# Delta-rule attention, then linear attention, each followed by routed experts

A Trainium2 kernel in raw Bass, and a series of changes to it. Each change is traced through the code, then its result is given.

The kernel runs two layers over eight chunks of 64 steps: delta-rule attention with a mixture of experts, then linear attention with a second expert pass. TensorE does projections, transposes and expert matmuls into eight PSUM banks, and ScalarE does the activations. VectorE advances the delta state in sixteen blocks of four steps per chunk, while Pool forms the output products of those blocks in three groups. The products lie in two halves of `oq_mem`, which VectorE reduces into `o_p` before a DMA stores it. Each engine follows its own instruction stream, and counting semaphores such as `step`, `o_part` and `o_summed` order one engine's reads after another's writes.

## The inputs

The reference program's inputs, by name, type and shape:

~~~text
L0_attn_a_x: float32 [8, 512, 128]
L0_attn_a_Wq: float32 [128, 128]
L0_attn_a_Wk: float32 [128, 128]
L0_attn_a_Wv: float32 [128, 128]
L0_attn_a_Wb: float32 [16, 128]
L0_attn_a_Wo: float32 [128, 128]
L0_attn_a_conv_q: float32 [128, 4]
L0_attn_a_conv_k: float32 [128, 4]
L0_attn_a_conv_v: float32 [128, 4]
L0_attn_a_o_norm_w: float32 [8]
L0_attn_b_Wq: float32 [128, 128]
L0_attn_b_Wk: float32 [128, 128]
L0_attn_b_Wv: float32 [128, 128]
L0_attn_b_Wo: float32 [128, 128]
L0_attn_b_bo: float32 [128]
L0_ffn_Wg: float32 [128, 8]
L0_ffn_W1: float32 [8, 128, 256]
L0_ffn_W2: float32 [8, 256, 128]
~~~

## The kernel

This version passes the check below. Parts that the changes do not touch are left out, as marked.

~~~python
from contextlib import ExitStack
import concourse.bass as bass
from concourse import mybir
F32 = mybir.dt.float32
F32R = mybir.dt.float32r
ALU = mybir.AluOpType
ACT = mybir.ActivationFunctionType
AX_X = mybir.AxisListType.X
B, L, D = 8, 512, 128
H, HD = 16, 8
KC = 4
E, FF = 8, 256
EV = E // 2
CH = 64
NCH = L // CH
NT = B * CH
J = NT // 128
BS = 4
NB = CH // BS
O_GROUPS = ((0, 6), (6, 12), (12, NB))
PAIRS = BS * (BS - 1) // 2
FC = FF // 128
HV = HD + 1
NP = H // 2
LN_EPS, DELTA_EPS, LIN_EPS = 1e-5, 1e-6, 1e-5
QSCALE = float(HD) ** -0.5
def due(count):
    return not isinstance(count, int) or count > 0
def held(eng, count):
    return count if isinstance(count, int) else eng.snap(eng.to_reg(count))
def bc(ap, axis, n):
    ap = ap.unsqueeze(axis)
    shape = list(ap.shape)
    shape[axis] = n
    return ap.to_broadcast(shape)
def build(nc, d, out):
    with ExitStack() as ctx:
        def sb(name, shape, dtype=F32):
            return ctx.enter_context(nc.sbuf_tensor(name, shape, dtype))
        def sem(name):
            return ctx.enter_context(nc.semaphore(name))
# ... lines 42 to 154 left out
        bank = ctx.enter_context(nc.psum_tensor("bank", [128, 8, 512], F32))
        TB, QB, KB, MB, XB, ZB, YB = 0, 1, 2, 3, 4, 5, 7
        k_now = bank[:, TB, :].rearrange("p (d t) -> p d t", d=HD)
        nw = bank[:, YB, :].rearrange("p (d t) -> p d t", d=HD)
        def y_bank(e, wide):
            return YB if wide and e % 2 else XB
        s_qkv = nc.dram_tensor("s_qkv", [NCH, 3, B, D, CH], F32, kind="Internal").ap()
        s_beta = nc.dram_tensor("s_beta", [NCH, B, H, CH], F32, kind="Internal").ap()
        s_o = nc.dram_tensor("s_o", [B, H, HD, CH], F32, kind="Internal").ap()
        s_x = nc.dram_tensor("s_x", [NCH, 128, J * D], F32, kind="Internal").ap()
# ... lines 165 to 179 left out
        pre, kdot_ready, q_turned = sem("pre"), sem("kdot_ready"), sem("q_turned")
        taken, step, o_part = sem("taken"), sem("step"), sem("o_part")
        qk_products, qdot_plain, qdot_ready = sem("qk_products"), sem("qdot_plain"), sem("qdot_ready")
        oq_cleared, o_summed = sem("oq_cleared"), sem("o_summed")
        o_stored, o_loaded = sem("o_stored"), sem("o_loaded")
        o_squared, o_norms, o_log = sem("o_squared"), sem("o_norms"), sem("o_log")
# ... lines 186 to 189 left out
        xf_transposed, xfT_ready, xT_ready, xT_rest = sem("xf_transposed"), sem("xfT_ready"), sem("xT_ready"), sem("xT_rest")
        routed, route, lsub_ready = sem("routed"), sem("route"), sem("lsub_ready")
        pexp_ready, gate_ready, gate_taken = sem("pexp_ready"), sem("gate_ready"), sem("gate_taken")
        z_ready, hid_ready, y_part = sem("z_ready"), sem("hid_ready"), sem("y_part")
# ... lines 194 to 196 left out
        xb_loaded, qk_projected, phi_low = sem("xb_loaded"), sem("qk_projected"), sem("phi_low")
        phi_exp, phi_ready, v_projected = sem("phi_exp"), sem("phi_ready"), sem("v_projected")
        v_ready, qbd_ready = sem("v_ready"), sem("qbd_ready")
        k_transposed, ktok_ready, scores = sem("k_transposed"), sem("ktok_ready"), sem("scores")
        att_ready, numer, den_ready = sem("att_ready"), sem("numer"), sem("den_ready")
        rden_ready, lin_ready = sem("rden_ready"), sem("lin_ready")
        state_parts, state_masked, state_ready = sem("state_parts"), sem("state_masked"), sem("state_ready")
        lin_transposed, linT_ready, lin_projected = sem("lin_transposed"), sem("linT_ready"), sem("lin_projected")
        x3_ready = sem("x3_ready")
        psum_inv = sem("psum_inv")
        WEIGHTS = [(ident[:], d["ident"]), (wqkv[:], d["wqkv"]), (wtap[:, 0:3 * KC], d["conv"]), (wtap[:, 3 * KC], d["wbeta"]),
                   (ones_block[:], d["ones_block"]),
                   (w1, d["w1"]), (wo_a[:], d["wo_a"]), (onorm[:], d["onorm"]), (wg[:], d["wg"]),
                   (lower[:], d["lower"]), (w2[:], d["w2"]), (causal[:], d["causal"]),
                   (state_mask[:], d["state_mask"]), (head_mask[:], d["head_mask"]), (wqk_b[:], d["wqk_b"]),
                   (wv_b[:], d["wv_b"]), (wo_b[:], d["wo_b"]), (bo_rows[:], d["bo_rows"])]
        PREP_W = 5
        POOL_ALL = 10
        TAKES = 4
        FIRST = [i * (BS - 1) - i * (i - 1) // 2 for i in range(BS)]
        PRE_OPS = 2 + (BS - 1) + 2 * (BS - 1)
        GROUP_OPS = BS + 5
        NG = len(O_GROUPS)
        ROUTE_OPS = 8
        def scaled_even(n):
            return EV * (n - NCH + 2)
        block = ctx.enter_context(nc.Block())
        @block.sync
        def _(sp):
            def load_x(c):
                taken = held(sp, J * c)
                sp.wait_ge(go, 1)
                if due(taken):
                    sp.wait_ge(xn_ready, taken)
                sp.dma_start(x_in[:].rearrange("p j d -> p (j d)"), d["x"][c]).then_inc(x_loaded, 16)
            def pairs_out(c):
                one, two, three = held(sp, c + 1), held(sp, 2 * (c + 1)), held(sp, 3 * (c + 1))
                sp.wait_ge(go, 1)
                sp.wait_ge(qk_ready, two)
                sp.wait_ge(silu_ready, three)
                sp.wait_ge(beta_ready, one)
                for z in range(3):
                    sp.dma_start(s_qkv[c, z].rearrange("b p t -> p b t"),
# ... lines 240 to 262 left out
            def heads_out(c):
                last, this, stored = held(sp, c), held(sp, NG * (c + 1)), held(sp, 16 * (c + 1))
                added_to = held(sp, EV * (c - 1) + 1)
                sp.wait_ge(go, 1)
                sp.wait_ge(o_summed, this)
                sp.dma_start(s_o.rearrange("b h m t -> (b h) (m t)"),
                             o_p[:].rearrange("p m t -> p (m t)")).then_inc(o_stored, 16)
# ... lines 270 to 279 left out
            def store_mid(c):
                this = held(sp, EV * (c + 1))
                sp.wait_ge(go, 1)
                sp.wait_ge(odd_added, this)
                sp.dma_start(s_x[c], x_odd[:].rearrange("p j d -> p (j d)")).then_inc(x2_stored, 16)
# ... lines 285 to 291 left out
            def store_out(c):
                this = held(sp, EV * (NCH + c + 1))
                sp.wait_ge(go, 1)
                sp.wait_ge(odd_added, this)
                sp.dma_start(out[c], x_odd[:].rearrange("p j d -> p (j d)")).then_inc(x2_stored, 16)
# ... lines 297 to 349 left out
        def _(pool):
# ... lines 351 to 358 left out
            nc.gpsimd.memset(v_bd[:].rearrange("p b n r e -> p (b n r e)"), 0.0).then_inc(pool_ready, 1)
            pool.wait_ge(pool_ready, 8)
            for par in range(2):
                nc.gpsimd.memset(v_bd[64 * par:64 * par + 64, :, :, par, HD], 1.0).then_inc(pool_ready, 1)
# ... lines 363 to 368 left out
            def delta_keys(c):
                base = PRE_OPS * c
                pool.wait_ge(kv_loaded, 16 * 3 * (c + 1))
                if due(c):
                    pool.wait_ge(taken, TAKES * c)
                tt(keys, pin[:, 0], bc(beta_p[:], 1, HD), ALU.mult).then_inc(pre, 1)
                pool.wait_ge(pre, base + 1)
                for i in range(BS - 1):
                    last = tt(kk[:, :, FIRST[i]:FIRST[i + 1]], by_step[:, 0:HD, i + 1:], bc(k_step[:, :, i], 2, BS - 1 - i),
# ... lines 378 to 380 left out
            def delta_solve(c):
                base = PRE_OPS * c + 2 + BS - 1
                pool.wait_ge(kdot_ready, c + 1)
                for i in range(BS - 1):
                    part = wv_part[:, :, 0:BS - 1 - i]
                    pool.wait_ge(pre, base + 2 * i)
                    tt(part, bc(by_step[:, :, i], 2, BS - 1 - i), bc(kdot[:, FIRST[i]:FIRST[i + 1]], 1, 2 * HD), ALU.mult
                       ).then_inc(pre, 1)
                    pool.wait_ge(pre, base + 2 * i + 1)
                    tt(by_step[:, :, i + 1:], by_step[:, :, i + 1:], part, ALU.subtract).then_inc(pre, 1)
            def delta_queries(c):
                pool.wait_ge(q_loaded, 16 * (c + 1))
                pool.wait_ge(kv_loaded, 16 * 3 * (c + 1))
                if due(c):
                    pool.wait_ge(qdot_plain, c)
                tt(qk[:, :, 0], q_step[:, :, 0], k_step[:, :, 0], ALU.mult).then_inc(qk_products, 1)
                tt(qk[:, :, 1:3], bc(q_step[:, :, 1], 2, 2), k_step[:, :, 2:4], ALU.mult).then_inc(qk_products, 1)
                tt(qk[:, :, 3], q_step[:, :, 2], k_step[:, :, 3], ALU.mult).then_inc(qk_products, 1)
            def delta_outputs(c, g):
                first, end = O_GROUPS[g]
                n, at = slice(first, end), GROUP_OPS * (NG * c + g)
                oq = oq_mem[:, oq_size * (g % 2):oq_size * (g % 2) + (end - first) * BS * HD * (HD + 1)].rearrange(
                    "p (n j m d) -> p n j m d", j=BS, m=HD, d=HD + 1)
                later = later_u[:, :, 0:end - first]
                last_use = NG * c + (0, -1, 1)[g]
                if due(last_use):
                    pool.wait_ge(o_summed, last_use)
                pool.wait_ge(qdot_ready, 2 * (c + 1))
                pool.wait_ge(q_turned, c + 1)
                pool.wait_ge(step, 4 * (NB * c + end))
                if due(at):
                    pool.wait_ge(o_part, at)
                for i in range(2):
                    tt(later[:, i], u[:, n, :, 2 + i], bc(qdot[:, 1 + i, n], 2, HD), ALU.mult).then_inc(o_part, 1)
                for j in range(BS):
                    s_at = hist[:, first + (j > 0):end + (j > 0), :, :, BS]
                    tt(oq[:, :, j, :, 0:HD], s_at, bc(turned[:, n, j], 2, HD), ALU.mult
                       ).then_inc(o_part, 1)
                for j, k in ((0, 0), (2, 3)):
                    tt(oq[:, :, j, :, HD], u[:, n, :, k], bc(qdot[:, k, n], 2, HD), ALU.mult).then_inc(o_part, 1)
                pool.wait_ge(o_part, at + 2)
                tt(oq[:, :, 1, :, HD], later[:, 0], later[:, 1], ALU.add).then_inc(o_part, 1)
            def moe_add(n, e):
                pool.wait_ge(odd_scaled, EV * n + e // 2 + 1)
                if e > 3:
                    pool.wait_ge(odd_added, EV * n + e // 2 - 1)
                tt(x_odd[:], x_odd[:], y_odd[:], ALU.add).then_inc(odd_added, 1)
            def moe_finish(n):
                moe_add(n, E - 1)
                pool.wait_ge(odd_added, EV * n + EV - 1)
                pool.wait_ge(added, EV * (n + 1))
                tt(x_odd[:], x_odd[:], x2[:], ALU.add).then_inc(odd_added, 1)
            def step1(i, ahead=True, moe=True):
                if ahead:
                    delta_keys(i + 1)
                if not moe:
                    delta_outputs(i, 0)
                if ahead:
                    delta_solve(i + 1)
                if moe:
                    delta_outputs(i, 0)
                    moe_add(i - 2, 3)
                if ahead:
                    delta_queries(i + 1)
                delta_outputs(i, 1)
                if moe:
                    moe_add(i - 2, 5)
                    moe_finish(i - 2)
                delta_outputs(i, 2)
            delta_keys(0)
            delta_solve(0)
            delta_queries(0)
            pool.wait_ge(w1_split, 2)
            for g in range(2):
                column = oq_mem[:, oq_size * g:oq_size * (g + 1)].rearrange("p (n j m d) -> p n j m d", j=BS, m=HD, d=HD + 1)
                nc.gpsimd.memset(column[:, :, BS - 1, :, HD], 0.0).then_inc(oq_cleared, 1)
            step1(0, moe=False)
            step1(1, moe=False)
            with pool.Fori(2, NCH - 1) as i:
                step1(i)
            step1(NCH - 1, ahead=False)
            with pool.Fori(NCH - 2, 2 * NCH) as n:
                moe_add(n, 3)
                moe_add(n, 5)
                moe_finish(n)
        @block.scalar
        def _(act):
# ... lines 468 to 493 left out
            def lin_rstd(c):
                act.wait_ge(mv_ready, J * (c + 1))
                nc.scalar.activation(rstd[:], mv[:, :, 1], ACT.Ln, bias=eps_ln[:]).then_inc(rstd_log, 1)
                act.wait_ge(rstd_log, NCH + c + 1)
                nc.scalar.activation(rstd[:], rstd[:], ACT.Exp, scale=-0.5).then_inc(rstd_ready, 1)
            def delta_turn(c):
                act.wait_ge(q_loaded, 16 * (c + 1))
                if due(c):
                    act.wait_ge(o_part, NG * GROUP_OPS * c)
                nc.scalar.copy(q_t[:].rearrange("p t d -> p d t"), q_p[:]).then_inc(q_turned, 1)
            def prep_xnT(c, first=False, tb=KB):
# ... lines 505 to 521 left out
            def prep_beta(c):
                act.wait_ge(projected, 4 * c + 4)
                if due(16 * 4 * c):
                    act.wait_ge(qkv_stored, 16 * 4 * c)
                nc.scalar.activation(beta_T[:], bank[0:H, KB, :], ACT.Exp, scale=-1.0).then_inc(beta_exp, 1)
                act.wait_ge(beta_exp, c + 1)
                nc.scalar.activation(beta_T[:], beta_T[:], ACT.Ln, bias=one_col[0:H]).then_inc(beta_log, 1)
                act.wait_ge(beta_log, c + 1)
                nc.scalar.activation(beta_T[:], beta_T[:], ACT.Exp, scale=-1.0).then_inc(beta_ready, 1)
            def prep_square(c):
                act.wait_ge(silu_ready, 3 * c + 2)
                nc.scalar.activation(sq, qkv[:, 0:2], ACT.Square).then_inc(squared, 1)
# ... lines 534 to 540 left out
            def out_square(c):
                act.wait_ge(o_loaded, 16 * (c + 1))
                nc.scalar.activation(osq[:], o_T[:], ACT.Square).then_inc(o_squared, 1)
            def out_norm(c):
                act.wait_ge(o_norms, c + 1)
                nc.scalar.activation(orn[:], bank[:, MB, :], ACT.Ln, bias=eps_on[:], scale=1.0 / HD).then_inc(o_log, 1)
                act.wait_ge(o_log, c + 1)
                nc.scalar.activation(bank[:, MB, :], orn[:], ACT.Exp, scale=-0.5).then_inc(o_rnorm, 1)
            def lin_rstdf(n):
                act.wait_ge(mvf_ready, J * (n - NCH + 1))
                nc.scalar.activation(rstdf[:], mvf[:, :, 1], ACT.Ln, bias=eps_ln[:]).then_inc(rstdf_log, 1)
                act.wait_ge(rstdf_log, n + 1)
                nc.scalar.activation(rstdf[:], rstdf[:], ACT.Exp, scale=-0.5).then_inc(rstdf_ready, 1)
# ... lines 554 to 558 left out
            def moe_exp(n):
                act.wait_ge(lsub_ready, n + 1)
                nc.scalar.activation(pexp[:].rearrange("p j e -> p (j e)"), lsub[:].rearrange("p j e -> p (j e)"),
                                     ACT.Exp).then_inc(pexp_ready, 1)
# ... lines 563 to 567 left out
            def moe_expert(n, e):
                if due(E * n + e - 1):
                    act.wait_ge(y_part, E * n + e - 1)
                for f in range(FC):
                    act.wait_ge(z_ready, FC * (E * n + e) + f + 1)
                    nc.scalar.activation(hid[:, e % 2, f], bank[:, ZB + f, :], ACT.Relu).then_inc(hid_ready, 1)
            def moe_xf(n):
# ... lines 575 to 577 left out
                norm_rows(x_r, xf, neg_meanf, square_sumf, rstdf, n, meanf_ready, xf_centred, xf_squared, rstdf_log,
                          rstdf_ready, xf_ready)
            def moe_scale(n, e, wide=True):
                act.wait_ge(y_part, E * n + e + 1)
                if e < 2:
# ... lines 583 to 595 left out
                last.then_inc((even_scaled, odd_scaled)[e % 2], 1)
            def step1(i, prep=True, out=True, moe=True, tail=True):
                c, o, n = i + 2, i - 1, i - 2
                if moe:
                    moe_expert(n, 0)
                    if tail:
                        moe_scale(n - 1, 7, wide=False)
                    moe_exp(n)
                    moe_expert(n, 1)
                if prep:
                    prep_xn(c)
                if moe:
                    moe_expert(n, 2)
                if prep:
                    prep_xnT(c)
                if moe:
                    moe_scale(n, 1, wide=False)
                if out:
                    out_square(o)
                delta_turn(i)
                if moe:
                    moe_expert(n, 3)
                if out:
                    out_norm(o)
                if prep:
                    prep_sigmoid(c, 0)
                if moe:
                    moe_expert(n, 4)
                    moe_scale(n, 3, wide=False)
                if prep:
                    prep_sigmoid(c, 1)
                if moe:
                    moe_expert(n, 5)
                if out:
                    moe_xf(o)
                if moe:
                    moe_expert(n, 6)
                    moe_scale(n, 5, wide=False)
                if prep:
                    prep_sigmoid(c, 2)
                if out:
                    moe_xfT(o)
                    moe_split(o)
                if prep:
                    prep_square(c)
                    prep_beta(c)
                if moe:
                    moe_expert(n, 7)
                if prep:
                    prep_norm(c)
# ... lines 646 to 650 left out
            def lin_exp(c):
                act.wait_ge(phi_low, c + 1)
                nc.scalar.activation(phi_min[:], phi_min[:], ACT.Exp).then_inc(phi_exp, 1)
# ... lines 654 to 661 left out
            def lin_ktok(c):
                for half in range(2):
                    act.wait_ge(k_transposed, 2 * c + half + 1)
                    if half == 0:
                        if due(c):
                            act.wait_ge(state_parts, c)
                    nc.scalar.copy(k_tok[:, 4 * half:4 * half + 4], bank[:, (MB, TB)[half], :].rearrange(
                        "p (b f) -> p b f", b=4)).then_inc(ktok_ready, 1)
            def lin_outT(c):
                act.wait_ge(lin_transposed, c + 1)
                nc.scalar.copy(linT, bank[:, MB, :]).then_inc(linT_ready, 1)
# ... lines 673 to 773 left out
        def _(pe):
            def prep_transpose(c, tb=KB):
                pe.wait_ge(xn_ready, J * (c + 1))
                if due(c):
                    pe.wait_ge(xnT_ready, c)
                if tb == KB:
                    pe.wait_ge(qk_ready, 2 * c)
                for j in range(J):
                    last = nc.tensor.transpose(bank[:, tb, 128 * j:128 * j + 128], xn[:, j], ident[:])
                last.then_inc(xn_transposed, 1)
            def split_matmul(out_bank, terms):
# ... lines 785 to 788 left out
                return last
            def prep_project(c, z):
                if z == 0:
                    pe.wait_ge(xnT_ready, c + 1)
                    pe.wait_ge(xnT_rest, c + 1)
                if z < 2:
                    if due(c):
                        pe.wait_ge(qk_ready, 2 * c)
                else:
                    pe.wait_ge(silu_ready, 3 * c + 1)
                split_matmul(bank[:, (QB, KB, QB)[z], :],
                             [(KC * z + k, slice(k, k + CH)) for k in range(KC)]).then_inc(projected, 1)
            def prep_beta(c):
                pe.wait_ge(silu_ready, 3 * c + 2)
                split_matmul(bank[:, KB, :], [(3 * KC, slice(KC - 1, KC - 1 + CH))]).then_inc(projected, 1)
            def prep_norms(c):
                pe.wait_ge(squared, c + 1)
                pe.wait_ge(silu_ready, 3 * c + 3)
                pe.wait_ge(beta_exp, c + 1)
                for z in range(2):
                    last = nc.tensor.matmul(bank[:, QB + z, :], ones_block[:], sq[:, z], start=True, stop=True)
                last.then_inc(norms, 1)
            def out_norms(c):
                pe.wait_ge(o_squared, c + 1)
                if due(c):
                    pe.wait_ge(routed, c)
                if due(c):
                    pe.wait_ge(lsub_ready, c)
                nc.tensor.matmul(bank[:, MB, :], ones_block[:], osq[:], start=True, stop=True).then_inc(o_norms, 1)
            def out_project(c):
                pe.wait_ge(on_ready, c + 1)
                for j in range(J):
                    last = nc.tensor.matmul(bank[:, MB, 128 * j:128 * j + 128], on[:, 128 * j:128 * j + 128], wo_n[:],
                                            start=True, stop=True)
                last.then_inc(o_projected, 1)
            def moe_transpose(n):
                pe.wait_ge(xf_ready, J * (n + 1))
                for j in range(J):
                    last = nc.tensor.transpose(bank[:, MB, 128 * j:128 * j + 128], xf[:, j], ident[:])
                last.then_inc(xf_transposed, 1)
            def moe_route(n):
                pe.wait_ge(xfT_ready, n + 1)
                for j in range(J):
                    last = nc.tensor.matmul(bank[:, MB, E * j:E * j + E], xfT[:, 128 * j:128 * j + 128], wg[:],
                                            start=True, stop=True)
                last.then_inc(routed, 1)
            def moe_up(n, e):
                if e == 0:
                    pe.wait_ge(xT_ready, n + 1)
                    pe.wait_ge(xT_rest, n + 1)
                for f in range(FC):
                    if due(FC * (E * n + e - 1) + f + 1):
                        pe.wait_ge(hid_ready, FC * (E * n + e - 1) + f + 1)
                    part = slice(128 * f, 128 * f + 128)
                    nc.tensor.matmul(bank[:, ZB + f, :], w1_h[:, e, part], xT_h[:], start=True, stop=False)
                    nc.tensor.matmul(bank[:, ZB + f, :], w1_h[:, e, part], xT_l[:], start=False, stop=False)
                    nc.tensor.matmul(bank[:, ZB + f, :], w1_l[:, e, part], xT_h[:], start=False, stop=True
                                     ).then_inc(z_ready, 1)
            def moe_down(n, e, wide=True, first=False):
                pe.wait_ge(hid_ready, FC * (E * n + e + 1))
                if e % 2 == 0 and wide and not first:
                    pe.wait_ge(even_scaled, scaled_even(n) + e // 2)
                elif e % 2 == 0:
                    if due(EV * n + e // 2):
                        pe.wait_ge(odd_scaled, EV * n + e // 2)
                elif not wide:
                    pe.wait_ge(added, EV * n + e // 2 + 1)
                elif first:
                    pe.wait_ge(step, 4 * NB * NCH)
                elif due(EV * n + e // 2):
                    pe.wait_ge(odd_scaled, EV * n + e // 2)
                for j in range(J):
                    tokens = slice(128 * j, 128 * j + 128)
                    for f in range(FC):
                        last = nc.tensor.matmul(bank[:, y_bank(e, wide), tokens], hid[:, e % 2, f, tokens], w2[:, e, f],
                                                start=(f == 0), stop=(f == FC - 1))
                last.then_inc(y_part, 1)
            def moe_expert(n, e, wide=True, first=False):
                moe_up(n, e)
                if e >= 1:
                    moe_down(n, e - 1, wide, first and e <= 2)
            def step1(i, prep=True, out=True, moe=True):
                c, o, n = i + 2, i - 1, i - 2
                for e in range(3):
                    if moe:
                        moe_expert(n, e, wide=False)
                if prep:
                    prep_transpose(c)
                if out:
                    out_norms(o)
                if moe:
                    moe_expert(n, 3, wide=False)
                if prep:
                    prep_project(c, 0)
                if moe:
                    moe_expert(n, 4, wide=False)
                if out:
                    out_project(o)
                if prep:
                    prep_project(c, 1)
                if moe:
                    moe_expert(n, 5, wide=False)
                if prep:
                    prep_project(c, 2)
                if moe:
                    moe_up(n, 6)
                if out:
                    moe_transpose(o)
                if moe:
                    moe_down(n, 5, wide=False)
                if prep:
                    prep_beta(c)
                if moe:
                    moe_expert(n, 7, wide=False)
                if out:
                    moe_route(o)
                if prep:
                    prep_norms(c)
                if moe:
                    moe_down(n, E - 1, wide=False)
            pe.wait_ge(prep_loaded, 16 * PREP_W)
            pe.wait_ge(pool_ready, POOL_ALL)
            pe.wait_ge(taps_split, 2)
            prep_transpose(0, tb=TB)
            for z in range(3):
                prep_project(0, z)
            prep_beta(0)
            prep_transpose(1, tb=TB)
            prep_norms(0)
            for z in range(3):
                prep_project(1, z)
            prep_beta(1)
            prep_norms(1)
            pe.wait_ge(w_loaded, 16 * (len(WEIGHTS) - PREP_W))
            pe.wait_ge(w1_split, 2)
            pe.wait_ge(taps_ready, 1)
            step1(0, out=False, moe=False)
            step1(1, moe=False)
            step1(2)
            with pe.Fori(3, NCH - 2) as i:
                step1(i)
            for i in range(NCH - 2, NCH):
                step1(i, prep=False)
            def lin_project(c):
                pe.wait_ge(xnT_ready, NCH + c + 1)
                if due(3 * c):
                    pe.wait_ge(state_masked, 3 * c)
                for z in range(2):
                    last = nc.tensor.matmul(bank[:, QB + z, :], wqk_b[:, z], linT, start=True, stop=True)
                last.then_inc(qk_projected, 1)
                for b in range(B):
                    for par in range(2):
                        last = nc.tensor.matmul(bank[64 * par:64 * par + 64, TB, 64 * b:64 * b + 64],
                                                linT[:, CH * b:CH * b + CH], wv_b[:, par], start=True, stop=True)
                last.then_inc(v_projected, 1)
            def lin_ktok(c):
                pe.wait_ge(phi_ready, 3 * c + 2)
                pe.wait_ge(lsub_ready, NCH + c)
                for half in range(2):
                    if half == 1:
                        pe.wait_ge(v_ready, 2 * (c + 1))
                    for q in range(4):
                        b = 4 * half + q
                        last = nc.tensor.transpose(bank[:, (MB, TB)[half], 128 * q:128 * q + 128],
                                                   phi_k[:, b].rearrange("p r t -> p (r t)"), ident[:])
                    last.then_inc(k_transposed, 1)
            def lin_scores(c, j):
                if j == 0:
                    taken = held(pe, c + 1)
                    pe.wait_ge(go, 1)
                    pe.wait_ge(qbd_ready, taken)
                else:
                    read = held(pe, J * c + j)
                    pe.wait_ge(go, 1)
                    pe.wait_ge(att_ready, read)
                for p in range(2):
                    b = 2 * j + p
                    for par in range(2):
                        for r in range(2):
                            h = slice(64 * r, 64 * r + 64)
# ... lines 969 to 1013 left out
            def lin_pre(c):
                if due(c):
                    pe.wait_ge(state_masked, 3 * c)
                prep_transpose(NCH + c, tb=TB)
            def step2(i, lin=True, pre=True):
                n = NCH + i - 1
                moe_up(n, 0)
                moe_up(n, 1)
                if lin:
# ... lines 1023 to 1079 left out
        def _(dve):
# ... lines 1081 to 1090 left out
            def normed(dst, src, mvt, r, j, done):
                ts(dst[:, j], src[:, j], mvt[:, j, 0:1], r[:, j:j + 1], ALU.subtract, ALU.mult).then_inc(done, 1)
            def prep_xnT_rest(c, tb=KB):
                dve.wait_ge(xnT_ready, c + 1)
                tt(xnT_l[:, :, KC - 1:], bank[:, tb, :].rearrange("p (b t) -> p b t", b=B),
                   xnT_h[:, :, KC - 1:].bitcast(F32), ALU.subtract).then_inc(xnT_rest, 1)
# ... lines 1097 to 1102 left out
            def prep_qk(c):
                dve.wait_ge(norm_ready, c + 1)
                stt(qkv[:, 0], qkv[:, 0], QSCALE, bank[:, QB, :], ALU.mult, ALU.mult).then_inc(qk_ready, 1)
                tt(qkv[:, 1], qkv[:, 1], bank[:, KB, :], ALU.mult).then_inc(qk_ready, 1)
            def delta_take(c, first=False):
# ... lines 1108 to 1110 left out
                red(prod[:, :, :, HD].rearrange("p n m j -> p m n j"),
                    wv[:, HD:2 * HD].rearrange("p m (n j) -> p m n j", j=BS).unsqueeze(4), AX_X, ALU.add).then_inc(taken, 1)
                ts(nw, wv[:, 0:HD], -1.0, None, ALU.mult).then_inc(taken, 1)
                if first:
                    nc.vector.memset(hist[:, 0, :, :, BS], 0.0).then_inc(taken, 1)
                else:
                    dve.wait_ge(o_part, GROUP_OPS * (NG * (c - 1) + 1))
                    red(hist[:, 0, :, :, BS], hist[:, NB, :, :, BS].unsqueeze(3), AX_X, ALU.add).then_inc(taken, 1)
                nc.vector.tensor_copy(k_now, pin[:, 0]).then_inc(taken, 1)
                dve.wait_ge(taken, TAKES * (c + 1))
            def delta_products(c, n, first=False):
                t = slice(BS * n, BS * n + BS)
                for g, (begin, _) in enumerate(O_GROUPS):
                    if g and n == begin - 1 and not first:
                        dve.wait_ge(o_part, GROUP_OPS * (NG * (c - 1) + g + 1))
                if n:
                    dve.wait_ge(step, 4 * (NB * c + n))
                tt(prod[:, n, :, 0:HD], bc(hist[:, n, :, :, BS], 3, BS), bc(nw[:, :, t], 1, HD),
                   ALU.mult).then_inc(step, 1)
            def delta_u(c, n):
                dve.wait_ge(step, 4 * (NB * c + n) + 1)
                red(u[:, n], prod[:, n].rearrange("p m e j -> p m j e"), AX_X, ALU.add).then_inc(step, 1)
            def delta_outer(c, n):
                dve.wait_ge(step, 4 * (NB * c + n) + 2)
                tt(hist[:, n, :, :, 0:BS], bc(u[:, n], 2, HD), bc(k_now[:, :, BS * n:BS * n + BS], 1, HD), ALU.mult).then_inc(step, 1)
            def delta_state(c, n):
                dve.wait_ge(step, 4 * (NB * c + n) + 3)
                red(hist[:, n + 1, :, :, BS], hist[:, n], AX_X, ALU.add).then_inc(step, 1)
            def delta_kdot(c):
                dve.wait_ge(pre, PRE_OPS * c + BS)
                red(kdot[:], kk[:].rearrange("p d k n -> p k n d"), AX_X, ALU.add).then_inc(kdot_ready, 1)
            def delta_qdot(c):
                dve.wait_ge(qk_products, 3 * (c + 1))
                red(qdot[:, 0], qk[:, :, 0].rearrange("p d n -> p n d"), AX_X, ALU.add).then_inc(qdot_ready, 1)
                red(qdot[:, 1:], qk[:, :, 1:].rearrange("p d k n -> p k n d"), AX_X, ALU.add).then_inc(qdot_plain, 1)
            def delta_qdot_sign(c):
                dve.wait_ge(qdot_plain, c + 1)
                ts(qdot[:, 1:], qdot[:, 1:], -1.0, None, ALU.mult).then_inc(qdot_ready, 1)
            def delta_sum(c, g):
                first, end = O_GROUPS[g]
                dve.wait_ge(o_part, GROUP_OPS * (NG * c + g + 1))
                dve.wait_ge(oq_cleared, 2)
                if g == 0:
                    if due(c):
                        dve.wait_ge(o_stored, 16 * c)
                red(o_p[:, :, BS * first:BS * end].rearrange("p m t -> p t m"),
                    oq_mem[:, oq_size * (g % 2):oq_size * (g % 2) + (end - first) * BS * HD * (HD + 1)].rearrange(
                        "p (t m d) -> p t m d", m=HD, d=HD + 1), AX_X, ALU.add).then_inc(o_summed, 1)
            def out_on(c):
                dve.wait_ge(o_rnorm, c + 1)
                tt(on[:], o_T[:], bank[:, MB, :], ALU.mult).then_inc(on_ready, 1)
            def out_residual(c):
                dve.wait_ge(o_projected, c + 1)
                dve.wait_ge(xr_loaded, 16 * (c + 1))
                tt(x_r[:], x_r[:], bank[:, MB, :].rearrange("p (j d) -> p j d", j=J), ALU.add).then_inc(xr_ready, 1)
            def moe_xn(n, src, j):
                if j == 0:
                    dve.wait_ge(rstdf_ready, n + 1)
                    if due(n):
                        dve.wait_ge(xf_transposed, n)
                normed(xf, src, mvf, rstdf, j, xf_ready)
            def moe_logits(n):
                dve.wait_ge(routed, n + 1)
                lp = bank[:, MB, 0:J * E].rearrange("p (j e) -> p j e", j=J)
                nc.vector.tensor_copy(logit[:], lp).then_inc(route, 1)
                red(lmax[:], lp, AX_X, ALU.max).then_inc(route, 1)
            def moe_above(n):
                dve.wait_ge(route, ROUTE_OPS * n + 2)
                lp = bank[:, MB, 0:J * E].rearrange("p (j e) -> p j e", j=J)
                other, own = bc(logit[:], 2, E), bc(lp, 3, E)
                tt(above, other, own, ALU.is_gt).then_inc(route, 1)
                tt(same, other, own, ALU.is_equal).then_inc(route, 1)
                tt(lsub[:], lp, bc(lmax[:], 2, E), ALU.subtract).then_inc(lsub_ready, 1)
            def moe_ties(n):
                dve.wait_ge(route, ROUTE_OPS * n + 4)
                tt(same, same, bc(lower[:], 1, J), ALU.mult).then_inc(route, 1)
            def moe_ranks(n):
                dve.wait_ge(route, ROUTE_OPS * n + 5)
                red(rank[:], beaten[:].rearrange("p j e k f -> p j e (k f)"), AX_X, ALU.add).then_inc(route, 1)
            def moe_pick(n):
                dve.wait_ge(pexp_ready, n + 1)
                dve.wait_ge(route, ROUTE_OPS * n + 6)
                stt(pick[:], rank[:], 1.5, pexp[:], ALU.is_lt, ALU.mult).then_inc(route, 1)
            def moe_pick_sum(n):
                dve.wait_ge(route, ROUTE_OPS * n + 7)
                red(psum[:], pick[:], AX_X, ALU.add).then_inc(route, 1)
            def moe_pick_inverse(n):
                dve.wait_ge(route, ROUTE_OPS * n + 8)
                nc.vector.reciprocal(rsum[:], psum[:]).then_inc(psum_inv, 1)
            def moe_weights(n):
# ... lines 1201 to 1214 left out
            def moe_split(n):
                dve.wait_ge(xT_ready, n + 1)
                tt(xT_l[:], xfT[:], xT_h[:].bitcast(F32), ALU.subtract).then_inc(xT_rest, 1)
# ... lines 1218 to 1235 left out
            def moe_add(n, e, src=x2):
                dve.wait_ge(even_scaled, scaled_even(n) + e // 2 + 1)
                if e:
                    dve.wait_ge(added, EV * n + e // 2)
                elif due(EV * n):
                    dve.wait_ge(odd_added, EV * n)
                tt(x2[:], y_even[:], src if src is x3 else src[:], ALU.add).then_inc(added, 1)
            dve.wait_ge(prep_loaded, 16 * PREP_W)
            tt(wtap[:, 0:3 * KC].rearrange("p (z k) f -> p z k f", k=KC), bc(wqkv[:], 2, KC),
# ... lines 1245 to 1247 left out
            tt(wtap_l[:], wtap, wtap_h[:].bitcast(F32), ALU.subtract).then_inc(taps_split, 1)
            def between(i, blk, gap, prep, out, moe, ahead):
                c, o, n = i + 2, i - 1, i - 2
                at = (blk, gap)
# ... lines 1252 to 1283 left out
                if out:
# ... lines 1285 to 1298 left out
                    elif at == (15, 3):
                        moe_ties(o)
            def step1(i, prep=True, out=True, moe=True, ahead=True, first=False):
                delta_take(i, first)
                for blk in range(NB):
                    delta_products(i, blk, first)
                    between(i, blk, 0, prep, out, moe, ahead)
                    delta_u(i, blk)
                    between(i, blk, 1, prep, out, moe, ahead)
                    delta_outer(i, blk)
                    between(i, blk, 2, prep, out, moe, ahead)
                    delta_state(i, blk)
                    between(i, blk, 3, prep, out, moe, ahead)
# ... lines 1312 to 1332 left out
            def lin_pre(c):
                dve.wait_ge(xb_loaded, 16 * (c + 1))
                stats(x_b, bn6, mv, bn_done, mv_ready, c)
# ... lines 1336 to 1341 left out
            def lin_phi_low(c):
                dve.wait_ge(qk_projected, c + 1)
                ts(phi_min[:], bank[:, QB:QB + 2, :], 0.0, None, ALU.min).then_inc(phi_low, 1)
            def lin_phi(c):
                dve.wait_ge(phi_exp, c + 1)
                for r in range(2):
                    stt(phi_k[:, :, r], bank[:, KB, :].rearrange("p (b t) -> p b t", b=B), 0.0,
                        phi_min[:, 1].rearrange("p (b t) -> p b t", b=B), ALU.max, ALU.add).then_inc(phi_ready, 1)
                stt(phi_q, bank[:, QB, :], 0.0, phi_min[:, 0], ALU.max, ALU.add).then_inc(phi_ready, 1)
                dve.wait_ge(phi_ready, 3 * c + 3)
                for h in range(HD):
# ... lines 1353 to 1361 left out
            def lin_out(c, j):
                dve.wait_ge(numer, J * c + j + 1)
                src = bank[:, (TB, MB)[j % 2], 0:H * HV].rearrange("p (h e) -> p h e", h=H)
                ts(den[:, j], src[:, :, HD], LIN_EPS, None, ALU.add).then_inc(den_ready, 1)
                dve.wait_ge(den_ready, J * c + j + 1)
                nc.vector.reciprocal(rden[:, j], den[:, j]).then_inc(rden_ready, 1)
# ... lines 1368 to 1370 left out
            def lin_state(c):
# ... lines 1372 to 1377 left out
                dve.wait_ge(state_masked, 3 * (c + 1))
                tt(state[:], state[:], dstate, ALU.add).then_inc(state_ready, 1)
            def lin_residual(c):
                dve.wait_ge(lin_projected, c + 1)
                dve.wait_ge(kept, c + 1)
                if due(c):
                    dve.wait_ge(added, EV * (NCH + c - 1) + 1)
                tt(x3, x_keep[:], bank[:, MB, :].rearrange("p (j d) -> p j d", j=J), ALU.add).then_inc(x3_ready, 1)
                dve.wait_ge(x3_ready, c + 1)
                stats(x3, bn6f, mvf, bnf_done, mvf_ready, c)
            def lin_keep(c):
                if due(c):
                    dve.wait_ge(x3_ready, c)
                tt(x_keep[:], x_b[:], bc(bo_rows[:], 1, J), ALU.add).then_inc(kept, 1)
            def step2(i, lin=True, pre=True, src=x3):
                n = NCH + i - 1
# ... lines 1394 to 1458 left out
def kernel(**inputs):
# ... lines 1460 to 1462 left out
    def a(name):
        return np.asarray(inputs["L0_" + name])
    f = np.float32
    def rows(x):
        x = x.reshape(J, 2, NCH, CH, D).transpose(2, 1, 3, 0, 4)
        return np.ascontiguousarray(x.reshape(NCH, 128, J * D))
    p = np.arange(128)
    convs = np.stack([a("attn_a_conv_q").T, a("attn_a_conv_k").T, a("attn_a_conv_v").T])
    arrays = {
# ... lines 1472 to 1476 left out
        "onorm": np.tile(a("attn_a_o_norm_w"), H)[:, None],
# ... lines 1478 to 1493 left out
    d = {k: nc.dram_tensor("in_" + k, v.shape, mybir.dt.from_np(v.dtype), kind="ExternalInput").ap()
         for k, v in arrays.items()}
    out = nc.dram_tensor("out_x", (NCH, 128, J * D), F32, kind="ExternalOutput").ap()
# ... lines 1497 to 1501 left out
~~~

## The check

Each version is built for the chip and then run in the instruction-level simulator with its race detector on. The run must end, and the outputs must be finite and agree with the reference within bounds. A version can fail by a data race (a PSUM bank conflict among them), a semaphore race, a deadlock, NaN or inf, wrong values, a read of memory that it has not written, or a refusal by the build. The simulator fills memory that was never written with NaN and refuses most reads of bytes that still belong to an earlier tile.

## Change 1, to the kernel above

~~~diff
--- before.py
+++ after.py
@@ -215,7 +215,7 @@
         TAKES = 4
         FIRST = [i * (BS - 1) - i * (i - 1) // 2 for i in range(BS)]
         PRE_OPS = 2 + (BS - 1) + 2 * (BS - 1)
-        GROUP_OPS = BS + 5
+        GROUP_OPS = BS + 6
         NG = len(O_GROUPS)
         ROUTE_OPS = 8
         def scaled_even(n):
@@ -420,6 +420,9 @@
                     tt(oq[:, :, j, :, HD], u[:, n, :, k], bc(qdot[:, k, n], 2, HD), ALU.mult).then_inc(o_part, 1)
                 pool.wait_ge(o_part, at + 2)
                 tt(oq[:, :, 1, :, HD], later[:, 0], later[:, 1], ALU.add).then_inc(o_part, 1)
+                pool.wait_ge(o_part, at + 2 + BS)
+                rows = oq.rearrange("p n j m d -> p (n j m) d")
+                tt(rows[:, :, HD // 2:HD], rows[:, :, 0:HD // 2], rows[:, :, HD // 2:HD], ALU.add).then_inc(o_part, 1)
             def moe_add(n, e):
                 pool.wait_ge(odd_scaled, EV * n + e // 2 + 1)
                 if e > 3:
@@ -1155,7 +1158,7 @@
                         dve.wait_ge(o_stored, 16 * c)
                 red(o_p[:, :, BS * first:BS * end].rearrange("p m t -> p t m"),
                     oq_mem[:, oq_size * (g % 2):oq_size * (g % 2) + (end - first) * BS * HD * (HD + 1)].rearrange(
-                        "p (t m d) -> p t m d", m=HD, d=HD + 1), AX_X, ALU.add).then_inc(o_summed, 1)
+                        "p (t m d) -> p t m d", m=HD, d=HD + 1)[:, :, :, HD // 2:], AX_X, ALU.add).then_inc(o_summed, 1)
             def out_on(c):
                 dve.wait_ge(o_rnorm, c + 1)
                 tt(on[:], o_T[:], bank[:, MB, :], ALU.mult).then_inc(on_ready, 1)
~~~

The change adds to `delta_outputs` a Pool add that folds columns 0 to 3 of each `oq` row into columns 4 to 7, raises `GROUP_OPS` by one, and makes `delta_sum` reduce from column `HD // 2`. Two things are to be checked: whether the wait at `at + 2 + BS` covers every product the add reads, and whether every `o_part` threshold matches the increments made per group.

On Pool, a core takes its share of an instruction only after its share of the one before, and an instruction completes when all eight cores are done (the Trainium skill, GPSIMD Engine Reference). So `o_part` counts a group in program order: two `later` products, then four `tt(oq[:, :, j, :, 0:HD], ...)`. With `at` made by earlier groups, `at + 2 + BS` is `at + 6`, the last of those four. They write columns 0 to 7 of every row, all that the add reads. It writes columns 4 to 7 in place; column 8, filled by the other instructions, is untouched.

A group increments 2 + 4 + 2 + 1 + 1 = 10 times, and `GROUP_OPS` is 4 + 6 = 10. `delta_sum` waits for 10 * (3c + g + 1), so the fold is included. `at` is 10 * (3c + g), `delta_turn` waits for 30c, and `delta_take` and `delta_products` count whole groups through the same constant. The reduce adds columns 4 to 8: four pair sums and the column `HD` term, all nine addends.

Verdict: it passes the check.

Result: the version passed the check.

## Change 2, on top of change 1

~~~diff
--- before.py
+++ after.py
@@ -215,7 +215,7 @@
         TAKES = 4
         FIRST = [i * (BS - 1) - i * (i - 1) // 2 for i in range(BS)]
         PRE_OPS = 2 + (BS - 1) + 2 * (BS - 1)
-        GROUP_OPS = BS + 6
+        GROUP_OPS = BS + 5
         NG = len(O_GROUPS)
         ROUTE_OPS = 8
         def scaled_even(n):
~~~

The change sets `GROUP_OPS` back to `BS + 5` and leaves the folding add in `delta_outputs`, with its `o_part` increment, and the narrowed reduce in `delta_sum` as they are. Two things are to be checked: whether the `o_part` wait in `delta_sum` covers the folding add of its group, and whether the Pool waits built on `at` still cover the instructions whose results they guard.

In `delta_outputs` a group increments `o_part` ten times: two `later` products, four `oq` products, two column `HD` products, the `later` add, and last the folding add. `delta_sum` for c = 0, g = 0 waits with `dve.wait_ge(o_part, GROUP_OPS * (NG * c + g + 1))`, now 9 * 1 = 9. The ninth increment belongs to the `later` add. Its wait on `oq_cleared` counts two early memsets, and the one on `o_stored` is not due at c = 0. VectorE's reduce can therefore read columns 4 to 8 of `oq_mem` while Pool's fold still writes columns 4 to 7. A row read too early loses columns 0 to 3.

For group k = 3c + g, earlier groups make 10k increments but `at` is 9k. At k = 0 both are 0, so `at + 2` and `at + 2 + BS` are exact. At k = 1, `at + 2` is 11, reached by the first `later` product alone, and `at + 6` is 15, one `oq` product short. This second fault begins at group 1; the reduce is already unordered at group 0.

Verdict: it fails with a data race.

Result: the version failed with a data race.

~~~text
RaceCondition: Single-core race (core 0)
READ(oq_mem) without proper synchronization with prior op WRITE(oq_mem) which is Pool instruction #47, but this READ is only synchronized with Pool instructions through #46.
Prior Instruction I-553 :  PL TensorTensor wait:S[o_part]>=6 out=[dt.float32@oq_mem_set+4:[[3456, 128], [9, 192], [1, 4]]] in=[dt.float32@oq_mem_set:[[3456, 128], [9, 192], [1, 4]], dt.float32@oq_mem_set+4:[[3456, 128], [9, 192], [1, 4]]] op=AluOpType.add  update:S[o_part]++1
Current Instruction I-5463 : DVE TensorReduce wait:S[oq_cleared]>=2 out=[dt.float32@o_p_set:[[512, 128], [1, 24], [64, 8]]] in=[dt.float32@oq_mem_set+4:[[3456, 128], [9, 192], [1, 5]]] op=AluOpType.add axis=AxisListType.X  update:S[o_summed]++1
~~~

## Change 3, to the kernel above

~~~diff
--- before.py
+++ after.py
@@ -215,7 +215,7 @@
         TAKES = 4
         FIRST = [i * (BS - 1) - i * (i - 1) // 2 for i in range(BS)]
         PRE_OPS = 2 + (BS - 1) + 2 * (BS - 1)
-        GROUP_OPS = BS + 5
+        GROUP_OPS = BS + 6
         NG = len(O_GROUPS)
         ROUTE_OPS = 8
         def scaled_even(n):
~~~

The change raises `GROUP_OPS` from `BS + 5` to `BS + 6` and leaves the instructions of `delta_outputs` and `delta_sum` as they are. Two things are to be checked: whether the increments of `o_part` made by earlier groups reach the `at` that `delta_outputs` waits for, and whether the `o_part` thresholds in `delta_sum`, `delta_take`, `delta_products` and `delta_turn` can be reached when each is awaited.

`delta_outputs` increments `o_part` for two `later` products, four `oq` products, two column `HD` products and one add: 2 + 4 + 2 + 1 = 9 per group. With `GROUP_OPS` at 4 + 6 = 10, `at` is 0 for c = 0, g = 0, so the first group runs and leaves `o_part` at 9. For g = 1, `at` is 10 * (3 * 0 + 1) = 10. Every increment of that group stands behind `pool.wait_ge(o_part, at)` in Pool's own stream. The tenth increment must come from an instruction that waits for it, so Pool cannot pass.

`delta_sum` for c = 0, g = 0 waits for 10 * (0 + 0 + 1) = 10 as well, with 9 made. VectorE stops there, `o_summed` is not raised, and `heads_out` on the sync queue lacks its three counts. For c = 1, `delta_take` asks for 10, `delta_products` for 20 and 30, and `delta_turn` for 30, where chunk 0 can make only 27. VectorE waits on Pool and Pool on itself, so the run cannot end.

Verdict: it deadlocks.

Result: the version deadlocked.

~~~text
DeadlockException: Deadlock detected!
simulate(): machine quiescent with 26 timeline(s) still parked — deadlock:
  core 0 I-1178: parked on SemWait { wait: SyncWait { sync_type: semaphore, id: 116, ant_name: Some("xn_transposed"), wait_mode: sem_ge_imm, wait_value: Some(4), wait_reg: None }, receive_overhead_ns: 4 }
  core 0 I-120: parked on SemWait { wait: SyncWait { sync_type: semaphore, id: 137, ant_name: Some("qk_ready"), wait_mode: sem_ge_imm, wait_value: Some(6), wait_reg: None }, receive_overhead_ns: 0 }
  core 0 I-2870: parked on DeviceAcquire { device: Engine { engine: PE, component: WAIT_STAGE }, role: OTHER, parts: DeviceParts { mask: 65535, mode: 0 } }
[cut]
~~~
